# Conditioned transformer block: modulated RMS norm, 16-head attention and gated FFN

A Trainium2 kernel in raw Bass, and a series of changes to it. Each change is traced through the code, then its result is given.

The batch is cut into groups of four, and each `step(p, c, b, a)` runs up to four groups at different stages: the feed-forward window of `p` (the last two members of the group before it and its own first two), attention of `c`, raw scores and row maxima of `b`, and first norm with query, key and value projections of `a`. Every engine but sync walks the same slots from -2 to 20 in its own queue, and work of a group that passes slot 20 continues in the next step as `p`, at slot `s + SLOTS`. PSUM banks are shared: `pv[0]` holds value projections, the transposed maxima and attention outputs in turn, `pv[1]` also serves as `ffn_y`, and the score banks also take query, key and feed-forward products. Only semaphore counts order the engines, mostly written as a per-group total plus an index within the group.

## The inputs

The reference program's inputs, by name, type and shape:

~~~text
x: float32 [32, 128, 128]
cond_256: float32 [32, 32]
L0_cond_Wq: float32 [128, 128]
L0_cond_Wk: float32 [128, 128]
L0_cond_Wv: float32 [128, 128]
L0_cond_Wo: float32 [128, 128]
L0_cond_g1w: float32 [128, 32]
L0_cond_g1b: float32 [128]
L0_cond_b1w: float32 [128, 32]
L0_cond_b1b: float32 [128]
L0_cond_g2w: float32 [128, 32]
L0_cond_g2b: float32 [128]
L0_cond_b2w: float32 [128, 32]
L0_cond_b2b: float32 [128]
L0_cond_gate_w: float32 [512, 128]
L0_cond_hid_w: float32 [512, 128]
L0_cond_out_w: float32 [128, 512]
~~~

## The kernel

This version passes the check below.

~~~python
from contextlib import ExitStack
import concourse.bass as bass
from concourse import mybir
ALU = mybir.AluOpType
ACT = mybir.ActivationFunctionType
AX = mybir.AxisListType
F32 = mybir.dt.float32
F32R = mybir.dt.float32r
BF16 = mybir.dt.bfloat16
EPS = 1e-6
def bass_cond_transformer_block(
    nc: bass.Bass,
    x: bass.AP,
    cond: bass.AP,
    mod_w: bass.AP,
    mod_b: bass.AP,
    attn_w: bass.AP,
    ffn_in_w: bass.AP,
    ffn_out_w: bass.AP,
    out: bass.AP,
):
    L, B, D = x.shape
    DT = cond.shape[0]
    H = 16
    DH = D // H
    HC = ffn_out_w.shape[1]
    NB = 4
    G = B // NB
    W = NB * L
    HQ = 4
    CH = H // HQ
    NK = NB * CH
    NP = 4
    VW = 32
    PARTS = 3
    Q_PART = [0, 0, 0, 1, 1, 2]
    K_PART = [0, 1, 2, 0, 1, 0]
    ROWS = DH * len(Q_PART)
    RAW_ROWS = 96
    SHIFT = RAW_ROWS
    STK = 16 * 2 * len(Q_PART)
    SCALE = float(DH) ** -0.5
    assert D == 128 and L == 128 and W == 512 and B % (2 * NB) == 0 and H * DH == D and HC == 4
    PV_LAG = 2
    RAW_LAG = 3
    OT, TR4, NORM, TRO, OTC, WO, X1 = 5, 7, 8, 9, 10, 10, 11
    XT2, XN2, HI2 = 14, 14, 15
    MS_SLOT, XT1, XN1 = -2, 0, 0
    HI1 = 5
    V_SLOT, VC_SLOT = 16, 18
    Q_SLOT, QHI, QREST, QMID, QLO = 15, 16, 17, 18, 20
    K_SLOT, KHI, KREST, KMID, KLO = 16, 17, 18, 19, 20
    CT_SLOT, SHIFT_SLOT = 19, 19
    FFN_SLOT = -2
    FFN_LATE = 5
    FIRST_SLOT, LAST_SLOT = -2, 20
    SLOTS = LAST_SLOT - FIRST_SLOT + 1
    HALF = NB // 2
    ctx = ExitStack()
    with ctx:
        def sb(name, shape, dt=F32):
            return ctx.enter_context(nc.sbuf_tensor(name, shape, dt))
        def bank(name):
            return ctx.enter_context(nc.psum_tensor(name, [128, 512], F32))
        def sem(name):
            return ctx.enter_context(nc.semaphore(name))
        cond_s = sb("cond_s", [DT, B])
        mod_w_s = sb("mod_w_s", [DT, 4, D])
        mod_b_s = sb("mod_b_s", [D, 4])
        attn_w_s = sb("attn_w_s", [D, 4, D])
        ffn_in_s = sb("ffn_in_s", [D, 2, HC * 128])
        ffn_out_s = sb("ffn_out_s", [128, HC, D])
        qk_hi = sb("qk_hi", [D, 2, D], F32R)
        qk_lo = sb("qk_lo", [D, 2, D], F32R)
        ffn_hi = sb("ffn_hi", [D, 2, HC * 128], F32R)
        ffn_lo = sb("ffn_lo", [D, 2, HC * 128], F32R)
        mod = sb("mod", [D, 4, B])
        ident = sb("ident", [128, 128])
        mhalf = sb("mhalf", [128, NB])
        ones = sb("ones", [H * NB, L], BF16)
        x_s = sb("x_s", [L, B * D])
        sqx = sb("sqx", [L, NB, D])
        sq1 = sb("sq1", [L, NB])
        ms1 = sb("ms1", [L, NB])
        inv1 = sb("inv1", [L, NB])
        xs1 = sb("xs1", [L, NB, D])
        xn1 = sb("xn1", [D, NB, L])
        xn1_hi = sb("xn1_hi", [D, W], F32R)
        xn1_lo = sb("xn1_lo", [D, W], F32R)
        qp = sb("qp", [D, PARTS, W], BF16)
        kp = sb("kp", [D, PARTS, W], BF16)
        q_rest = sb("q_rest", [D, W])
        k_rest = sb("k_rest", [D, W])
        qs = [sb(f"qs{u}", [128, H, W], BF16) for u in range(2)]
        ks = [sb(f"ks{u}", [128, H, W], BF16) for u in range(2)]
        va = [sb(f"va{u}", [L, NB, H, VW]) for u in range(2)]
        nmax = sb("nmax", [L, 128])
        shift = sb("shift", [H * NB, 2, L], BF16)
        p_s = sb("p_s", [L, NP, HQ * L])
        ot_s = sb("ot_s", [128, 2, CH * L])
        rden = sb("rden", [L, H])
        o_s = sb("o_s", [L, D])
        oT_s = sb("oT_s", [D, L])
        x1 = sb("x1", [L, NB, D])
        sqx1 = sb("sqx1", [L, NB, D])
        ms2 = sb("ms2", [L, NB])
        inv2 = sb("inv2", [L, NB])
        xs2 = sb("xs2", [L, NB, D])
        xn2 = sb("xn2", [D, NB, L])
        xn2_hi = sb("xn2_hi", [D, 2, NB, L], F32R)
        xn2_lo = sb("xn2_lo", [D, 2, NB, L], F32R)
        th = sb("th", [128, 2, W])
        gated = sb("gated", [128, W])
        hT = sb("hT", [128, 2, W])
        resid = sb("resid", [L, 2, NB, D])
        score = [bank("score0"), bank("score1")]
        gate_up = [bank("gate"), bank("up")]
        pv = [bank("pv0"), bank("pv1")]
        ffn_y = pv[1]
        tok = bank("tok")
        small = bank("small")
        def ffn_banks(ch):
            return score if ch == 1 else gate_up
        s_x = [sem("s_xin0"), sem("s_xin1")]
        s_xrest = sem("s_xrest")
        s_modw, s_attnw, s_ffnin, s_ffnout = sem("s_modw"), sem("s_attnw"), sem("s_ffnin"), sem("s_ffnout")
        s_stack = [sem("s_stack0"), sem("s_stack1")]
        s_shiftrow = [sem("s_shiftrow0"), sem("s_shiftrow1")]
        s_out = sem("s_out")
        s_ident0, s_ident, s_mhalf, s_va0, s_ones = (sem("s_ident0"), sem("s_ident"), sem("s_mhalf"), sem("s_va0"),
                                                     sem("s_ones"))
        s_onerows = sem("s_onerows")
        s_zeroq, s_zerok = [sem("s_zeroq0"), sem("s_zeroq1")], [sem("s_zerok0"), sem("s_zerok1")]
        s_modp, s_mod, s_whi, s_wlo = sem("s_modp"), sem("s_mod"), sem("s_whi"), sem("s_wlo")
        s_sq1 = sem("s_sq1")
        s_ms1, s_inv1, s_xs1, s_xt1, s_xn1, s_hi1, s_lo1 = (sem("s_ms1"), sem("s_inv1"), sem("s_xs1"), sem("s_xt1"),
                                                            sem("s_xn1"), sem("s_hi1"), sem("s_lo1"))
        s_v, s_va = sem("s_v"), sem("s_va")
        s_q, s_qhi, s_qrest, s_qmid, s_qlo = sem("s_q"), sem("s_qhi"), sem("s_qrest"), sem("s_qmid"), sem("s_qlo")
        s_k, s_khi, s_krest, s_kmid, s_klo = sem("s_k"), sem("s_khi"), sem("s_krest"), sem("s_kmid"), sem("s_klo")
        s_raw, s_max, s_maxT, s_shi, s_slo = sem("s_raw"), sem("s_max"), sem("s_maxT"), sem("s_shi"), sem("s_slo")
        s_score, s_exp, s_pv, s_ot, s_tr4, s_rden = (sem("s_score"), sem("s_exp"), sem("s_pv"), sem("s_ot"),
                                                     sem("s_tr4"), sem("s_rden"))
        s_o, s_oTp, s_oT, s_wo, s_x1 = sem("s_o"), sem("s_oTp"), sem("s_oT"), sem("s_wo"), sem("s_x1")
        s_ms2, s_inv2, s_xs2, s_xt2, s_xn2, s_hi2, s_lo2 = (sem("s_ms2"), sem("s_inv2"), sem("s_xs2"), sem("s_xt2"),
                                                            sem("s_xn2"), sem("s_hi2"), sem("s_lo2"))
        s_gate, s_up, s_tanh, s_gated, s_h, s_y, s_resid, s_fin = (
            sem("s_gate"), sem("s_up"), sem("s_tanh"), sem("s_gated"), sem("s_h"), sem("s_y"), sem("s_resid"),
            sem("s_fin"))
        def num(g):
            return g[0] * 2 + g[1]
        def plus(g, n):
            return (g[0] + (g[1] + n) // 2, (g[1] + n) % 2)
        def cols(g):
            return bass.ds(num(g) * W, W)
        def places(w):
            if isinstance(w[0], int):
                return {0: (HALF, NB), G: (0, HALF)}.get(num(w), (0, NB))
            return 0, NB
        def window_cols(w):
            p0, p1 = places(w)
            return bass.ds(num(w) * W + (p0 - HALF) * D, (p1 - p0) * D)
        def in_window(g, b):
            return (g[1] + (b >= HALF)) % 2, (b + HALF) % NB
        def run_steps(eng, step):
            last = (G // 2 - 1, 1)
            step(None, None, None, (0, 0))
            step(None, None, None, (0, 1))
            step(None, None, (0, 0), None)
            step(None, (0, 0), (0, 1), (1, 0))
            step((0, 0), (0, 1), (1, 0), (1, 1))
            with eng.Fori(1, G // 2 - 1) as i:
                for u in range(2):
                    step(plus((i, u), -1), (i, u), plus((i, u), 1), plus((i, u), 2))
            step(plus(last, -2), plus(last, -1), last, None)
            step(plus(last, -1), last, None, None)
            step(last, None, None, None, late=(G // 2, 0))
        def in_slot(p, c, s):
            return ([] if p is None else [(p, s + SLOTS)]) + ([] if c is None else [(c, s)])
        def windows(p, c, late):
            return ([(p, FFN_SLOT)] if p is not None else []) + (
                [(late, FFN_LATE)] if late is not None else [])
        block = ctx.enter_context(nc.Block())
        @block.sync
        def _(sp):
            def ahead(value):
                return value if isinstance(value, int) else sp.compute_val(value)
            def stack_rows(g, n, dst, parts, part_of, part, ready):
                sp.wait_ge(ready, n)
                for r in range(len(part_of)):
                    if part_of[r] == part:
                        sp.dma_start(dst[g[1]][DH * r:DH * r + DH, :, :].rearrange("d h w -> d (h w)"),
                                     parts[:, part, :]).then_inc(s_stack[g[1]], 16)
            def step(p, c, b, a, late=None):
                stores = []
                for w, _ in windows(p, c, late):
                    p0, p1 = places(w)
                    stores.append((ahead(num(w) * W + (p0 - HALF) * D), (p1 - p0) * D, ahead(num(w) + 1)))
                if c is not None:
                    scores_before, scores_done = ahead(NK * num(c)), ahead(NK * (num(c) + 1))
                if b is not None:
                    b_done = ahead(num(b) + 1)
                if a is not None:
                    a_done = ahead(num(a) + 1)
                for at, width, done in stores:
                    sp.wait_ge(s_fin, done)
                    sp.dma_start(out.rearrange("l b d -> l (b d)")[:, bass.ds(at, width)],
                                 x_s[:, bass.ds(at, width)]).then_inc(s_out, 16)
                if b is not None:
                    if c is not None:
                        sp.wait_ge(s_score, scores_before)
                    sp.wait_ge(s_shi, b_done)
                    sp.dma_start(qs[b[1]][SHIFT:SHIFT + 1, :, :].rearrange("d h w -> d (h w)"),
                                 shift[:, 0, :]).then_inc(s_shiftrow[b[1]], 16)
                    sp.wait_ge(s_slo, b_done)
                    sp.dma_start(qs[b[1]][SHIFT + 1:SHIFT + 2, :, :].rearrange("d h w -> d (h w)"),
                                 shift[:, 1, :]).then_inc(s_shiftrow[b[1]], 16)
                if a is not None:
                    if c is not None:
                        sp.wait_ge(s_score, scores_done)
                    else:
                        sp.wait_ge(s_zeroq[a[1]], 1)
                        sp.wait_ge(s_zerok[a[1]], 1)
                    stack_rows(a, a_done, qs, qp, Q_PART, 0, s_qhi)
                    stack_rows(a, a_done, qs, qp, Q_PART, 1, s_qmid)
                    stack_rows(a, a_done, ks, kp, K_PART, 0, s_khi)
                    stack_rows(a, a_done, ks, kp, K_PART, 1, s_kmid)
                    stack_rows(a, a_done, qs, qp, Q_PART, 2, s_qlo)
                    stack_rows(a, a_done, ks, kp, K_PART, 2, s_klo)
            x_cols = x.rearrange("l b d -> l (b d)")
            sp.dma_start(x_s[:, 0:W], x_cols[:, 0:W]).then_inc(s_x[0], 16)
            sp.dma_start(attn_w_s[:], attn_w).then_inc(s_attnw, 16)
            sp.dma_start(x_s[:, W:2 * W], x_cols[:, W:2 * W]).then_inc(s_x[1], 16)
            sp.dma_start(ffn_in_s[:], ffn_in_w).then_inc(s_ffnin, 16)
            sp.dma_start(ffn_out_s[:], ffn_out_w).then_inc(s_ffnout, 16)
            sp.dma_start(x_s[:, 2 * W:], x_cols[:, 2 * W:]).then_inc(s_xrest, 16)
            run_steps(sp, step)
            sp.wait_ge(s_out, 16 * (G + 1))
        @block.tensor
        def _(pe):
            def split_product(dst, w_hi, w_lo, v_hi, v_lo):
                pe.matmul(dst, w_hi, v_hi, start=True, stop=False)
                pe.matmul(dst, w_hi, v_lo, start=False, stop=False)
                return pe.matmul(dst, w_lo, v_hi, start=False, stop=True)
            def a_transpose(g, c, b):
                pe.wait_ge(s_xs1, num(g) + 1)
                pe.wait_ge(s_xn1, NB * num(g) + b)
                if c is not None and b == 0:
                    pe.wait_ge(s_x1, NB * num(c))
                if c is not None and b == 3:
                    pe.wait_ge(s_x1, NB * num(c) + 1)
                pe.transpose(small[:, 0:L], xs1[:, b, :], ident[:]).then_inc(s_xt1, 1)
            def a_values(g, c):
                pe.wait_ge(s_xn1, NB * (num(g) + 1))
                pe.wait_ge(s_va, num(g))
                if c is not None:
                    pe.wait_ge(s_ot, NB * num(c) + 3)
                for b in range(NB):
                    mm = pe.matmul(pv[0][:, b * L:(b + 1) * L], xn1[:, b, :], attn_w_s[:, 2, :], start=True, stop=True)
                mm.then_inc(s_v, 1)
            def a_query(g, c):
                if c is not None:
                    pe.wait_ge(s_exp, NK * (num(c) + 1) - 1)
                else:
                    pe.wait_ge(s_qrest, num(g))
                pe.wait_ge(s_lo1, 2 * (num(g) + 1))
                split_product(score[0][:], qk_hi[:, 0, :], qk_lo[:, 0, :], xn1_hi[:], xn1_lo[:]).then_inc(s_q, 1)
            def a_key(g, c):
                if c is not None:
                    pe.wait_ge(s_exp, NK * (num(c) + 1))
                else:
                    pe.wait_ge(s_krest, num(g))
                split_product(score[1][:], qk_hi[:, 1, :], qk_lo[:, 1, :], xn1_hi[:], xn1_lo[:]).then_inc(s_k, 1)
            def b_raw(g, p, k):
                b, ch = k // CH, k % CH
                if k == 0:
                    pe.wait_ge(s_stack[g[1]], STK * (g[0] + 1))
                    if p is not None:
                        pe.wait_ge(s_h, HC * (num(p) + 1))
                if k >= 2:
                    pe.wait_ge(s_max, NK * num(g) + k - 1)
                for j in range(HQ):
                    h = ch * HQ + j
                    mm = pe.matmul(gate_up[k % 2][:, j * L:(j + 1) * L], qs[g[1]][0:RAW_ROWS, h, b * L:(b + 1) * L],
                                   ks[g[1]][0:RAW_ROWS, h, b * L:(b + 1) * L], start=True, stop=True)
                mm.then_inc(s_raw, 1)
            def b_maxT(g, c):
                pe.wait_ge(s_max, NK * (num(g) + 1))
                pe.wait_ge(s_va, min(num(g) + 2, G) if isinstance(g[0], int) else num(g) + 2)
                if c is not None:
                    pe.wait_ge(s_ot, NB * num(c) + 3)
                pe.transpose(pv[0][:, 0:L], nmax[:], ident[:]).then_inc(s_maxT, 1)
            def c_scores(g, p, k):
                b, ch = k // CH, k % CH
                if k == 0:
                    pe.wait_ge(s_shiftrow[g[1]], 32 * (g[0] + 1))
                    pe.wait_ge(s_exp, NK * num(g))
                    ready = min(num(g) + 2, G) if isinstance(g[0], int) else num(g) + 2
                    pe.wait_ge(s_qrest, ready)
                    pe.wait_ge(s_krest, ready)
                    if p is not None:
                        pe.wait_ge(s_h, HC * num(p) + 2)
                if k >= 2:
                    pe.wait_ge(s_exp, NK * num(g) + k - 1)
                for j in range(HQ):
                    h = ch * HQ + j
                    mm = pe.matmul(score[k % 2][:, j * L:(j + 1) * L], ks[g[1]][:, h, b * L:(b + 1) * L],
                                   qs[g[1]][:, h, b * L:(b + 1) * L], start=True, stop=True)
                mm.then_inc(s_score, 1)
            def c_pv(g, p, k):
                b, ch = k // CH, k % CH
                if k == 0:
                    pe.wait_ge(s_va, num(g) + 1)
                    pe.wait_ge(s_slo, num(g) + 1)
                    pe.wait_ge(s_ot, NB * num(g))
                if k == CH and p is not None:
                    pe.wait_ge(s_fin, num(p) + 1)
                if ch == 0 and b >= 2:
                    pe.wait_ge(s_ot, NB * num(g) + b - 1)
                pe.wait_ge(s_exp, NK * num(g) + k + 1)
                for j in range(HQ):
                    h = ch * HQ + j
                    mm = pe.matmul(pv[b % 2][VW * j:VW * j + VW, ch * L:(ch + 1) * L], va[g[1]][:, b, h, :],
                                   p_s[:, k % NP, j * L:(j + 1) * L], start=True, stop=True)
                mm.then_inc(s_pv, 1)
            def c_tr4(g, b):
                pe.wait_ge(s_ot, NB * num(g) + b + 1)
                pe.wait_ge(s_o, NB * num(g) + b)
                pe.wait_ge(s_xn2, NB * num(g) + max(b - 1, 0))
                for ch in range(CH):
                    mm = pe.transpose(tok[:, ch * 128:(ch + 1) * 128], ot_s[:, b % 2, ch * L:(ch + 1) * L], ident[:])
                mm.then_inc(s_tr4, 1)
            def c_tro(g, b, a):
                pe.wait_ge(s_o, NB * num(g) + b + 1)
                pe.wait_ge(s_x1, NB * num(g) + b)
                if a is not None and b < 2:
                    pe.wait_ge(s_xn1, NB * num(a) + b + 3)
                pe.transpose(small[:, 0:L], o_s[:], ident[:]).then_inc(s_oTp, 1)
            def c_wo(g, b):
                pe.wait_ge(s_oT, NB * num(g) + b + 1)
                pe.matmul(small[:, L:2 * L], oT_s[:], attn_w_s[:, 3, :], start=True, stop=True).then_inc(s_wo, 1)
            def d_xt2(g, b):
                pe.wait_ge(s_xs2, NB * num(g) + b + 1)
                pe.wait_ge(s_o, NB * num(g) + min(b + 2, NB))
                pe.wait_ge(s_xn2, NB * num(g) + b)
                pe.transpose(tok[:, 0:L], xs2[:, b, :], ident[:]).then_inc(s_xt2, 1)
            def d_gate_up(w, c, ch):
                if ch == 0:
                    if isinstance(w[0], int):
                        pe.wait_ge(s_lo2, min(NB * num(w) + HALF, NB * G))
                        b_done = min(num(w) + 2, G)
                    else:
                        pe.wait_ge(s_lo2, NB * num(w) + HALF)
                        b_done = num(w) + 2
                    pe.wait_ge(s_max, NK * b_done)
                    pe.wait_ge(s_h, HC * num(w))
                elif ch == 1:
                    ready = min(num(w) + 3, G) if isinstance(w[0], int) else num(w) + 3
                    pe.wait_ge(s_qrest, ready)
                    pe.wait_ge(s_krest, ready)
                    pe.wait_ge(s_exp, min(NK * (num(w) + 1), NK * G) if isinstance(w[0], int) else NK * (num(w) + 1))
                    pe.wait_ge(s_h, HC * num(w))
                else:
                    before = {2: 0, 3: 2}[ch]
                    pe.wait_ge(s_gated, HC * num(w) + before + 1)
                p0, p1 = places(w)
                cs, ns = slice(ch * 128, ch * 128 + 128), slice(p0 * L, p1 * L)
                hi, lo = (x[:, w[1], p0:p1, :].rearrange("d b l -> d (b l)") for x in (xn2_hi, xn2_lo))
                gate, up = ffn_banks(ch)
                split_product(gate[:, ns], ffn_hi[:, 0, cs], ffn_lo[:, 0, cs], hi, lo).then_inc(s_gate, 1)
                if ch > 1:
                    pe.wait_ge(s_h, HC * num(w) + before + 1)
                split_product(up[:, ns], ffn_hi[:, 1, cs], ffn_lo[:, 1, cs], hi, lo).then_inc(s_up, 1)
            def d_out(w, ch):
                if ch == 0:
                    pe.wait_ge(s_ot, min(NB * (num(w) + 1), NB * G) if isinstance(w[0], int) else NB * (num(w) + 1))
                    pe.wait_ge(s_fin, num(w))
                pe.wait_ge(s_h, HC * num(w) + ch + 1)
                p0, p1 = places(w)
                for p in range(p0, p1):
                    mm = pe.matmul(ffn_y[:, p * D:(p + 1) * D], hT[:, ch % 2, p * L:(p + 1) * L], ffn_out_s[:, ch, :],
                                   start=(ch == 0 and p == p0), stop=(ch == HC - 1), skip_group_check=True)
                mm.then_inc(s_y, 1)
            def step(p, c, b, a, late=None):
                for s in range(FIRST_SLOT, LAST_SLOT + 1):
                    for w, first in windows(p, c, late):
                        if 0 <= s - first < HC:
                            d_gate_up(w, c, s - first)
                        if 0 <= s - first - 1 < HC:
                            d_out(w, s - first - 1)
                    if c is not None and 0 <= s < NK:
                        c_scores(c, p, s)
                    if c is not None and 0 <= s - PV_LAG < NK:
                        c_pv(c, p, s - PV_LAG)
                    if b is not None and 0 <= s - RAW_LAG < NK:
                        b_raw(b, p, s - RAW_LAG)
                    if a is not None and s in range(XT1, XT1 + 4 * NB, 4):
                        a_transpose(a, c, (s - XT1) // 4)
                    if a is not None and s == V_SLOT:
                        a_values(a, c)
                    for g, at in in_slot(p, c, s):
                        for n in range(NB):
                            if at == 4 * n + TR4:
                                c_tr4(g, n)
                            if at == 4 * n + TRO:
                                c_tro(g, n, a)
                            if at == 4 * n + WO:
                                c_wo(g, n)
                            if at == 4 * n + XT2:
                                d_xt2(g, n)
                    if b is not None and s == CT_SLOT:
                        b_maxT(b, c)
                    if a is not None and s == Q_SLOT:
                        a_query(a, c)
                    if a is not None and s == K_SLOT:
                        a_key(a, c)
            pe.wait_ge(s_modw, 48)
            for i in range(4):
                mm = pe.matmul(small[:, i * B:(i + 1) * B], mod_w_s[:, i, :], cond_s[:], start=True, stop=True)
            mm.then_inc(s_modp, 1)
            pe.wait_ge(s_mod, 4)
            pe.wait_ge(s_ident, 1)
            pe.wait_ge(s_attnw, 16)
            pe.wait_ge(s_ffnout, 16)
            pe.wait_ge(s_wlo, 2)
            pe.wait_ge(s_onerows, 64)
            run_steps(pe, step)
        @block.scalar
        def _(act):
            def a_norm(g, b):
                act.wait_ge(s_xt1, NB * num(g) + b + 1)
                if b == 0:
                    act.wait_ge(s_v, num(g))
                    act.wait_ge(s_lo1, 2 * num(g))
                act.activation(xn1[:, b, :], small[:, 0:L], ACT.Identity,
                               scale=mod[:, 0, bass.ds(num(g) * NB + b, 1)],
                               bias=mod[:, 1, bass.ds(num(g) * NB + b, 1)]).then_inc(s_xn1, 1)
            def a_values(g, c):
                act.wait_ge(s_v, num(g) + 1)
                if c is not None:
                    act.wait_ge(s_pv, NK * (num(c) + 1))
                act.activation(va[g[1]][:, :, :, 0:DH].rearrange("l b h d -> l (b h) d"),
                               pv[0][:].rearrange("l (n d) -> l n d", d=DH), ACT.Copy).then_inc(s_va, 1)
            def a_high(g, ready, src, dst, done):
                act.wait_ge(ready, num(g) + 1)
                before = plus(g, -1)
                if not (isinstance(g[0], int) and num(g) == 0):
                    act.wait_ge(s_stack[before[1]], STK * (before[0] + 1))
                act.activation(dst[:, 0, :], src[:], ACT.Copy).then_inc(done, 1)
            def a_middle(g, ready, rest, dst, done):
                act.wait_ge(ready, num(g) + 1)
                act.activation(dst[:, 1, :], rest[:], ACT.Copy).then_inc(done, 1)
            def c_exp(g, k):
                act.wait_ge(s_score, NK * num(g) + k + 1)
                if k == 0:
                    act.wait_ge(s_pv, NK * num(g))
                if k >= NP:
                    act.wait_ge(s_pv, NK * num(g) + k - NP + 1)
                act.activation(p_s[:, k % NP, :], score[k % 2][:], ACT.Exp, scale=SCALE).then_inc(s_exp, 1)
            def c_ot(g, b):
                act.wait_ge(s_pv, NK * num(g) + CH * (b + 1))
                if b >= 2:
                    act.wait_ge(s_tr4, NB * num(g) + b - 1)
                else:
                    act.wait_ge(s_tr4, NB * num(g))
                act.activation(ot_s[:, b % 2, :], pv[b % 2][:], ACT.Copy).then_inc(s_ot, 1)
            def c_oT(g, b):
                act.wait_ge(s_oTp, NB * num(g) + b + 1)
                act.wait_ge(s_wo, NB * num(g) + b)
                act.activation(oT_s[:], small[:, 0:L], ACT.Copy).then_inc(s_oT, 1)
            def d_norm(g, b):
                act.wait_ge(s_xt2, NB * num(g) + b + 1)
                act.wait_ge(s_lo2, NB * num(g))
                act.activation(xn2[:, b, :], tok[:, 0:L], ACT.Identity,
                               scale=mod[:, 2, bass.ds(num(g) * NB + b, 1)],
                               bias=mod[:, 3, bass.ds(num(g) * NB + b, 1)]).then_inc(s_xn2, 1)
            def d_tanh(w, ch):
                act.wait_ge(s_gate, HC * num(w) + ch + 1)
                if ch < 2:
                    act.wait_ge(s_gated, HC * num(w))
                else:
                    act.wait_ge(s_gated, HC * num(w) + ch - 1)
                ns = slice(places(w)[0] * L, places(w)[1] * L)
                act.activation(th[:, ch % 2, ns], ffn_banks(ch)[0][:, ns], ACT.Tanh, scale=0.5).then_inc(s_tanh, 1)
            def step(p, c, b, a, late=None):
                for s in range(FIRST_SLOT, LAST_SLOT + 1):
                    for w, first in windows(p, c, late):
                        if 0 <= s - first < HC:
                            d_tanh(w, s - first)
                    for g, at in in_slot(p, c, s):
                        for n in range(NB):
                            if at == 4 * n + OTC:
                                c_oT(g, n)
                    if c is not None and 0 <= s < NK:
                        c_exp(c, s)
                    for g, at in in_slot(p, c, s):
                        for n in range(NB):
                            if at == 4 * n + OT:
                                c_ot(g, n)
                            if at == 4 * n + XN2:
                                d_norm(g, n)
                    if a is not None and s in range(XN1, XN1 + 4 * NB, 4):
                        a_norm(a, (s - XN1) // 4)
                    if a is not None and s == VC_SLOT:
                        a_values(a, c)
                    if a is not None and s == QHI:
                        a_high(a, s_q, score[0], qp, s_qhi)
                    if a is not None and s == QMID:
                        a_middle(a, s_qrest, q_rest, qp, s_qmid)
                    if a is not None and s == KHI:
                        a_high(a, s_k, score[1], kp, s_khi)
                    if a is not None and s == KMID:
                        a_middle(a, s_krest, k_rest, kp, s_kmid)
            act.dma_start(mod_w_s[:], mod_w).then_inc(s_modw, 16)
            act.dma_start(cond_s[:], cond).then_inc(s_modw, 16)
            act.dma_start(mod_b_s[:], mod_b).then_inc(s_modw, 16)
            act.wait_ge(s_ones, 1)
            for u in range(2):
                act.wait_ge(s_zerok[u], 1)
                for row in (SHIFT, SHIFT + 1):
                    act.dma_start(ks[u][row:row + 1, :, :].rearrange("d h w -> d (h w)"), ones[:]).then_inc(s_onerows, 16)
            act.wait_ge(s_mod, 4)
            act.wait_ge(s_va0, 4)
            run_steps(act, step)
        @block.vector
        def _(dve):
            def a_mean(g, c):
                if c is None:
                    dve.wait_ge(s_x[g[1]], 16)
                else:
                    dve.wait_ge(s_xrest, 16)
                dve.wait_ge(s_ms1, num(g))
                for b in range(NB):
                    xb = x_s[:, bass.ds(num(g) * W + b * D, D)]
                    dve.scalar_tensor_tensor(out=sqx[:, b, :], in0=xb, scalar=1.0 / D, in1=xb, op0=ALU.mult, op1=ALU.mult,
                                             accum_out=sq1[:, b:b + 1]).then_inc(s_sq1, 1)
                dve.wait_ge(s_sq1, NB * (num(g) + 1))
                dve.tensor_scalar(ms1[:], sq1[:], EPS, None, ALU.add).then_inc(s_ms1, 1)
            def a_hi(g, n):
                dve.wait_ge(s_xn1, NB * num(g) + 2 * n + 2)
                if n == 0:
                    dve.wait_ge(s_k, num(g))
                    dve.wait_ge(s_lo1, 2 * num(g))
                dve.tensor_copy(xn1_hi[:, 2 * n * L:2 * (n + 1) * L],
                                xn1[:, 2 * n:2 * n + 2, :].rearrange("d b l -> d (b l)")).then_inc(s_hi1, 1)
            def a_rest(g, src, parts, rest, high, lowest, done):
                dve.wait_ge(high, num(g) + 1)
                dve.wait_ge(lowest, num(g))
                dve.tensor_tensor(rest[:], src[:], parts[:, 0, :], ALU.subtract).then_inc(done, 1)
            def b_max(g, k):
                b, ch = k // CH, k % CH
                dve.wait_ge(s_raw, NK * num(g) + k + 1)
                if k == 0:
                    dve.wait_ge(s_maxT, num(g))
                heads = nmax[:, ch * HQ * NB:(ch + 1) * HQ * NB].rearrange("l (j b) -> l j b", b=NB)
                dve.tensor_reduce(heads[:, :, b], gate_up[k % 2][:].rearrange("l (j m) -> l j m", j=HQ),
                                  AX.X, ALU.max, negate=True).then_inc(s_max, 1)
            def b_shift(g):
                dve.wait_ge(s_maxT, num(g) + 1)
                before = plus(g, -1)
                if not (isinstance(g[0], int) and num(g) == 0):
                    dve.wait_ge(s_shiftrow[before[1]], 32 * (before[0] + 1))
                dve.tensor_copy(shift[:, 0, :], pv[0][0:H * NB, 0:L]).then_inc(s_shi, 1)
                dve.wait_ge(s_shi, num(g) + 1)
                dve.tensor_tensor(shift[:, 1, :], pv[0][0:H * NB, 0:L], shift[:, 0, :],
                                  ALU.subtract).then_inc(s_slo, 1)
            def c_norm(g, b):
                dve.wait_ge(s_tr4, NB * num(g) + b + 1)
                heads = tok[:].rearrange("l (h v) -> l h v", v=VW)
                dve.reciprocal(rden[:], heads[:, :, DH]).then_inc(s_rden, 1)
                dve.wait_ge(s_rden, NB * num(g) + b + 1)
                dve.wait_ge(s_oTp, NB * num(g) + b)
                dve.tensor_tensor(o_s[:].rearrange("l (h d) -> l h d", h=H), heads[:, :, 0:DH],
                                  rden[:].unsqueeze(2).to_broadcast([L, H, DH]), ALU.mult).then_inc(s_o, 1)
            def c_x1(g, b):
                dve.wait_ge(s_wo, NB * num(g) + b + 1)
                if b == 0:
                    dve.wait_ge(s_resid, 2 * num(g))
                dve.tensor_tensor(x1[:, b, :], small[:, L:2 * L], x_s[:, bass.ds(num(g) * W + b * D, D)],
                                  ALU.add).then_inc(s_x1, 1)
                dve.wait_ge(s_x1, NB * num(g) + b + 1)
                dve.wait_ge(s_ms2, NB * num(g))
                dve.tensor_tensor_reduce(sqx1[:, b, :], x1[:, b, :], x1[:, b, :], 1.0 / D, EPS, ALU.mult, ALU.add,
                                         ms2[:, b:b + 1]).then_inc(s_ms2, 1)
            def d_hi(g, b):
                dve.wait_ge(s_xn2, NB * num(g) + b + 1)
                if b == HALF:
                    dve.wait_ge(s_up, HC * num(g))
                    dve.wait_ge(s_lo2, NB * num(g) + HALF)
                u, p = in_window(g, b)
                dve.tensor_copy(xn2_hi[:, u, p, :], xn2[:, b, :]).then_inc(s_hi2, 1)
            def d_hidden(w, ch):
                ns = slice(places(w)[0] * L, places(w)[1] * L)
                dve.wait_ge(s_tanh, HC * num(w) + ch + 1)
                dve.wait_ge(s_h, HC * num(w) + ch)
                dve.scalar_tensor_tensor(out=gated[:, ns], in0=th[:, ch % 2, ns], scalar=1.0, in1=ffn_banks(ch)[0][:, ns],
                                         op0=ALU.add, op1=ALU.mult).then_inc(s_gated, 1)
                dve.wait_ge(s_up, HC * num(w) + ch + 1)
                dve.wait_ge(s_gated, HC * num(w) + ch + 1)
                if ch < 2:
                    dve.wait_ge(s_y, HC * num(w))
                else:
                    dve.wait_ge(s_y, HC * num(w) + ch - 1)
                dve.scalar_tensor_tensor(out=hT[:, ch % 2, ns], in0=gated[:, ns], scalar=0.5, in1=ffn_banks(ch)[1][:, ns],
                                         op0=ALU.mult, op1=ALU.mult).then_inc(s_h, 1)
            def d_final(w):
                p0, p1 = places(w)
                dve.wait_ge(s_y, HC * (num(w) + 1))
                if isinstance(w[0], int) and num(w) == G:
                    dve.wait_ge(s_resid, 2 * G)
                else:
                    dve.wait_ge(s_resid, 2 * num(w) + 1)
                dve.tensor_tensor(x_s[:, window_cols(w)], ffn_y[:, p0 * D:p1 * D],
                                  resid[:, w[1], p0:p1, :].rearrange("l b d -> l (b d)"), ALU.add).then_inc(s_fin, 1)
            def step(p, c, b, a, late=None):
                for s in range(FIRST_SLOT, LAST_SLOT + 1):
                    if a is not None and s == MS_SLOT:
                        a_mean(a, c)
                    for w, first in windows(p, c, late):
                        if 0 <= s - first < HC:
                            d_hidden(w, s - first)
                        if s == first + HC:
                            d_final(w)
                    for g, at in in_slot(p, c, s):
                        for n in range(NB):
                            if at == 4 * n + NORM:
                                c_norm(g, n)
                            if at == 4 * n + X1:
                                c_x1(g, n)
                            if at == 4 * n + HI2:
                                d_hi(g, n)
                    if b is not None and 0 <= s - RAW_LAG < NK:
                        b_max(b, s - RAW_LAG)
                    if a is not None and s in (HI1, HI1 + 8):
                        a_hi(a, (s - HI1) // 8)
                    if b is not None and s == SHIFT_SLOT:
                        b_shift(b)
                    if a is not None and s == QREST:
                        a_rest(a, score[0], qp, q_rest, s_qhi, s_qlo, s_qrest)
                    if a is not None and s == KREST:
                        a_rest(a, score[1], kp, k_rest, s_khi, s_klo, s_krest)
            dve.memset(qs[0][:].bitcast(F32), 0.0).then_inc(s_zeroq[0], 1)
            dve.memset(ones[:], 1.0).then_inc(s_ones, 1)
            dve.wait_ge(s_modp, 1)
            dve.wait_ge(s_modw, 48)
            for i in range(4):
                dve.tensor_scalar(mod[:, i, :], small[:, i * B:(i + 1) * B], mod_b_s[:, i:i + 1], None,
                                  ALU.add).then_inc(s_mod, 1)
            dve.wait_ge(s_attnw, 16)
            dve.tensor_copy(qk_hi[:], attn_w_s[:, 0:2, :]).then_inc(s_whi, 1)
            dve.wait_ge(s_mhalf, 2)
            dve.wait_ge(s_ffnin, 16)
            dve.tensor_copy(ffn_hi[:], ffn_in_s[:]).then_inc(s_whi, 1)
            run_steps(dve, step)
        @block.gpsimd
        def _(pool):
            def a_inv(g):
                pool.wait_ge(s_ms1, num(g) + 1)
                pool.wait_ge(s_xs1, num(g))
                pool.tensor_tensor(inv1[:], ms1[:], mhalf[:], ALU.pow).then_inc(s_inv1, 1)
            def a_scale(g):
                pool.wait_ge(s_inv1, num(g) + 1)
                pool.wait_ge(s_xt1, NB * num(g))
                pool.tensor_tensor(xs1[:], x_s[:, cols(g)].rearrange("l (b d) -> l b d", b=NB),
                                   inv1[:].unsqueeze(2).to_broadcast([L, NB, D]), ALU.mult).then_inc(s_xs1, 1)
            def a_lo(g, n):
                pool.wait_ge(s_hi1, 2 * num(g) + n + 1)
                if n == 0:
                    pool.wait_ge(s_k, num(g))
                at = slice(2 * n * L, 2 * (n + 1) * L)
                pool.tensor_tensor(xn1_lo[:, at], xn1[:, 2 * n:2 * n + 2, :].rearrange("d b l -> d (b l)"),
                                   xn1_hi[:, at].bitcast(F32), ALU.subtract).then_inc(s_lo1, 1)
            def a_lowest(g, rest, parts, mid, done):
                pool.wait_ge(mid, num(g) + 1)
                before = plus(g, -1)
                if not (isinstance(g[0], int) and num(g) == 0):
                    pool.wait_ge(s_stack[before[1]], STK * (before[0] + 1))
                pool.tensor_tensor(parts[:, 2, :], rest[:], parts[:, 1, :], ALU.subtract).then_inc(done, 1)
            def d_inv(g, b):
                pool.wait_ge(s_ms2, NB * num(g) + b + 1)
                pool.wait_ge(s_xs2, NB * num(g))
                pool.tensor_tensor(inv2[:, b:b + 1], ms2[:, b:b + 1], mhalf[:, 0:1], ALU.pow).then_inc(s_inv2, 1)
            def d_scale(g, b):
                pool.wait_ge(s_inv2, NB * num(g) + b + 1)
                pool.wait_ge(s_xt2, NB * num(g))
                pool.tensor_tensor(xs2[:, b, :], x1[:, b, :], inv2[:, b:b + 1].to_broadcast([L, D]),
                                   ALU.mult).then_inc(s_xs2, 1)
            def d_lo(g, b):
                pool.wait_ge(s_hi2, NB * num(g) + b + 1)
                if b == HALF:
                    pool.wait_ge(s_up, HC * num(g))
                u, p = in_window(g, b)
                pool.tensor_tensor(xn2_lo[:, u, p, :], xn2[:, b, :], xn2_hi[:, u, p, :].bitcast(F32),
                                   ALU.subtract).then_inc(s_lo2, 1)
            def d_resid(g, b):
                pool.wait_ge(s_x1, NB * num(g) + b + HALF)
                if b == HALF:
                    pool.wait_ge(s_fin, num(g))
                u, p = in_window(g, b)
                pool.tensor_tensor(resid[:, u, p:p + HALF, :], x1[:, b:b + HALF, :],
                                   x_s[:, bass.ds(num(g) * W + b * D, HALF * D)].rearrange("l (b d) -> l b d", b=HALF),
                                   ALU.add).then_inc(s_resid, 1)
            def step(p, c, b, a, late=None):
                for s in range(FIRST_SLOT, LAST_SLOT + 1):
                    for g, at in in_slot(p, c, s):
                        for n in range(NB):
                            if at == 4 * n + X1:
                                d_inv(g, n)
                                d_scale(g, n)
                            if at == 4 * n + HI2:
                                d_lo(g, n)
                            if at == 4 * n + X1 + 2 and n % HALF == HALF - 1:
                                d_resid(g, n + 1 - HALF)
                    if a is not None and s == MS_SLOT:
                        a_inv(a)
                        a_scale(a)
                    if a is not None and s in (HI1, HI1 + 8):
                        a_lo(a, (s - HI1) // 8)
                    if a is not None and s == QLO:
                        a_lowest(a, q_rest, qp, s_qmid, s_qlo)
                    if a is not None and s == KLO:
                        a_lowest(a, k_rest, kp, s_kmid, s_klo)
            pool.memset(ident[:], 0.0).then_inc(s_ident0, 1)
            pool.memset(mhalf[:], -0.5).then_inc(s_mhalf, 1)
            pool.memset(nmax[:], 0.0).then_inc(s_mhalf, 1)
            pool.memset(ks[0][:].bitcast(F32), 0.0).then_inc(s_zerok[0], 1)
            pool.wait_ge(s_ident0, 1)
            pool.affine_select(out=ident[:], in_=ident[:], compare_op=ALU.not_equal, fill=1.0, base=0,
                               pattern=[[-1, 128]], channel_multiplier=1).then_inc(s_ident, 1)
            pool.memset(qs[1][:].bitcast(F32), 0.0).then_inc(s_zeroq[1], 1)
            pool.memset(ks[1][:].bitcast(F32), 0.0).then_inc(s_zerok[1], 1)
            pool.wait_ge(s_whi, 1)
            pool.tensor_tensor(qk_lo[:], attn_w_s[:, 0:2, :], qk_hi[:].bitcast(F32), ALU.subtract).then_inc(s_wlo, 1)
            for u in range(2):
                pool.memset(va[u][:], 0.0).then_inc(s_va0, 1)
                pool.wait_ge(s_va0, 2 * u + 1)
                pool.memset(va[u][:, :, :, DH:DH + 1], 1.0).then_inc(s_va0, 1)
            pool.wait_ge(s_whi, 2)
            pool.tensor_tensor(ffn_lo[:], ffn_in_s[:], ffn_hi[:].bitcast(F32), ALU.subtract).then_inc(s_wlo, 1)
            pool.wait_ge(s_mhalf, 2)
            run_steps(pool, step)
def kernel(x, cond_256, L0_cond_Wq, L0_cond_Wk, L0_cond_Wv, L0_cond_Wo, L0_cond_g1w, L0_cond_g1b, L0_cond_b1w,
           L0_cond_b1b, L0_cond_g2w, L0_cond_g2b, L0_cond_b2w, L0_cond_b2b, L0_cond_gate_w, L0_cond_hid_w,
           L0_cond_out_w):
    import numpy as np
    import concourse.bacc as bacc
    from concourse.bass_utils import run_bass_kernel_spmd
    heads, dim = 16, 128
    x, cond = np.asarray(x), np.asarray(cond_256)
    wq, wk, wv, wo = (np.asarray(w) for w in (L0_cond_Wq, L0_cond_Wk, L0_cond_Wv, L0_cond_Wo))
    def dim_head(w):
        return w.reshape(heads, dim // heads, dim).transpose(1, 0, 2).reshape(dim, dim)
    hid = np.asarray(L0_cond_gate_w).shape[0]
    arrays = {
        "x": x.transpose(1, 0, 2),
        "cond": cond.T,
        "mod_w": np.stack([np.asarray(w).T for w in (L0_cond_g1w, L0_cond_b1w, L0_cond_g2w, L0_cond_b2w)], axis=1),
        "mod_b": np.stack([np.asarray(b) for b in (L0_cond_g1b, L0_cond_b1b, L0_cond_g2b, L0_cond_b2b)], axis=1),
        "attn_w": np.stack([dim_head(wq).T, dim_head(wk).T, wv.T, wo.T], axis=1),
        "ffn_in_w": np.stack([np.asarray(L0_cond_gate_w).T, np.asarray(L0_cond_hid_w).T], axis=1),
        "ffn_out_w": np.asarray(L0_cond_out_w).T.reshape(hid // 128, 128, dim).transpose(1, 0, 2),
    }
    arrays = {f"in_{n}": np.ascontiguousarray(a) for n, a in arrays.items()}
    nc = bacc.Bacc("TRN2", target_bir_lowering=False, num_devices=1)
    aps = [nc.dram_tensor(n, a.shape, mybir.dt.from_np(a.dtype), kind="ExternalInput").ap() for n, a in arrays.items()]
    batch, length, _ = x.shape
    out = nc.dram_tensor("out_y", (length, batch, dim), F32, kind="ExternalOutput").ap()
    bass_cond_transformer_block(nc, *aps, out)
    r = run_bass_kernel_spmd(nc, [arrays], core_ids=[0])
    return np.ascontiguousarray(r.results[0]["out_y"].transpose(1, 0, 2))
~~~

## The check

Each version is built for the chip and then run in the instruction-level simulator with its race detector on. The run must end, and the outputs must be finite and agree with the reference within bounds. A version can fail by a data race (a PSUM bank conflict among them), a semaphore race, a deadlock, NaN or inf, wrong values, a read of memory that it has not written, or a refusal by the build. The simulator fills memory that was never written with NaN and refuses most reads of bytes that still belong to an earlier tile.

## Change 1, to the kernel above

~~~diff
--- before.py
+++ after.py
@@ -47,9 +47,9 @@
     XT2, XN2, HI2 = 14, 14, 15
     MS_SLOT, XT1, XN1 = -2, 0, 0
     HI1 = 5
-    V_SLOT, VC_SLOT = 16, 18
-    Q_SLOT, QHI, QREST, QMID, QLO = 15, 16, 17, 18, 20
-    K_SLOT, KHI, KREST, KMID, KLO = 16, 17, 18, 19, 20
+    V_SLOT, VC_SLOT = 20, 20
+    Q_SLOT, QHI, QREST, QMID, QLO = 15, 16, 18, 19, 20
+    K_SLOT, KHI, KREST, KMID, KLO = 16, 18, 19, 20, 20
     CT_SLOT, SHIFT_SLOT = 19, 19
     FFN_SLOT = -2
     FFN_LATE = 5
@@ -250,11 +250,11 @@
                 if c is not None and b == 3:
                     pe.wait_ge(s_x1, NB * num(c) + 1)
                 pe.transpose(small[:, 0:L], xs1[:, b, :], ident[:]).then_inc(s_xt1, 1)
-            def a_values(g, c):
+            def a_values(g, b):
                 pe.wait_ge(s_xn1, NB * (num(g) + 1))
                 pe.wait_ge(s_va, num(g))
-                if c is not None:
-                    pe.wait_ge(s_ot, NB * num(c) + 3)
+                if b is not None:
+                    pe.wait_ge(s_slo, num(b) + 1)
                 for b in range(NB):
                     mm = pe.matmul(pv[0][:, b * L:(b + 1) * L], xn1[:, b, :], attn_w_s[:, 2, :], start=True, stop=True)
                 mm.then_inc(s_v, 1)
@@ -286,8 +286,9 @@
                 mm.then_inc(s_raw, 1)
             def b_maxT(g, c):
                 pe.wait_ge(s_max, NK * (num(g) + 1))
-                pe.wait_ge(s_va, min(num(g) + 2, G) if isinstance(g[0], int) else num(g) + 2)
-                if c is not None:
+                if c is None:
+                    pe.wait_ge(s_va, 2)
+                else:
                     pe.wait_ge(s_ot, NB * num(c) + 3)
                 pe.transpose(pv[0][:, 0:L], nmax[:], ident[:]).then_inc(s_maxT, 1)
             def c_scores(g, p, k):
@@ -386,18 +387,19 @@
                     for w, first in windows(p, c, late):
                         if 0 <= s - first < HC:
                             d_gate_up(w, c, s - first)
-                        if 0 <= s - first - 1 < HC:
-                            d_out(w, s - first - 1)
                     if c is not None and 0 <= s < NK:
                         c_scores(c, p, s)
                     if c is not None and 0 <= s - PV_LAG < NK:
                         c_pv(c, p, s - PV_LAG)
+                    for w, first in windows(p, c, late):
+                        if 0 <= s - first - 1 < HC:
+                            d_out(w, s - first - 1)
                     if b is not None and 0 <= s - RAW_LAG < NK:
                         b_raw(b, p, s - RAW_LAG)
                     if a is not None and s in range(XT1, XT1 + 4 * NB, 4):
                         a_transpose(a, c, (s - XT1) // 4)
                     if a is not None and s == V_SLOT:
-                        a_values(a, c)
+                        a_values(a, b)
                     for g, at in in_slot(p, c, s):
                         for n in range(NB):
                             if at == 4 * n + TR4:
@@ -616,11 +618,6 @@
                 for s in range(FIRST_SLOT, LAST_SLOT + 1):
                     if a is not None and s == MS_SLOT:
                         a_mean(a, c)
-                    for w, first in windows(p, c, late):
-                        if 0 <= s - first < HC:
-                            d_hidden(w, s - first)
-                        if s == first + HC:
-                            d_final(w)
                     for g, at in in_slot(p, c, s):
                         for n in range(NB):
                             if at == 4 * n + NORM:
@@ -629,6 +626,11 @@
                                 c_x1(g, n)
                             if at == 4 * n + HI2:
                                 d_hi(g, n)
+                    for w, first in windows(p, c, late):
+                        if 0 <= s - first < HC:
+                            d_hidden(w, s - first)
+                        if s == first + HC:
+                            d_final(w)
                     if b is not None and 0 <= s - RAW_LAG < NK:
                         b_max(b, s - RAW_LAG)
                     if a is not None and s in (HI1, HI1 + 8):
~~~

The change moves the value projection and its copy to slot 20 behind `b_maxT`, delays several query and key split slots, replaces or narrows waits on `s_ot` and `s_va`, and reorders `d_out` and `d_hidden` within a slot. Two things are to be checked: whether `pv[0]` is copied into `va` before the next `c_pv` overwrites it, and whether the new queue orders leave no cycle of waits.

In a step, `b` is group `c`+1 and `a` is `c`+2. Let m be the next `c`. At slot 19 `b_maxT` for m waits for `s_ot` of the last `c_ot` read of `pv[0]`; without `c` it waits for `s_va` 2, the copies of groups 0 and 1. At slot 20 `a_values` for m+1 waits for `s_slo` m+1, so `b_shift` has read. The copy of m+1 brings `s_va` to m+2, while `c_pv` awaits m+1. It also awaits `s_exp` 16m+1 from `c_exp(m, 0)`, queued behind that copy. The Trainium skill (PSUM — Partial Sum Buffer) calls the ScalarE queue strict FIFO, so the copy ends before `c_pv` writes.

At slot 0 `c_x1(p, 3)` and `d_hi(p, 2)` precede `d_hidden(p, 2)`. They need `c_wo` and `d_xt2` of slot -1, behind `d_out(p, 0)`, which needs `d_hidden(p, 0)` of slot -2. `c_scores` needs `s_h` from slot -1 and `c_pv(c, p, 0)` needs `c_exp(c, 0)`; neither needs the `d_out` calls now behind them. The query chain runs 15, 16, 18, 19, 20, the key chain 16, 18, 19, 20, 20, and `b_maxT`, `b_shift`, `a_values`, copy 19, 19, 20, 20. Each of these waits points backward, so no circle closes.

Verdict: it passes the check.

Result: the version passed the check.

## Change 2, to the kernel above

~~~diff
--- before.py
+++ after.py
@@ -286,8 +286,9 @@
                 mm.then_inc(s_raw, 1)
             def b_maxT(g, c):
                 pe.wait_ge(s_max, NK * (num(g) + 1))
-                pe.wait_ge(s_va, min(num(g) + 2, G) if isinstance(g[0], int) else num(g) + 2)
-                if c is not None:
+                if c is None:
+                    pe.wait_ge(s_va, 2)
+                else:
                     pe.wait_ge(s_ot, NB * num(c) + 3)
                 pe.transpose(pv[0][:, 0:L], nmax[:], ident[:]).then_inc(s_maxT, 1)
             def c_scores(g, p, k):
~~~

The change makes `b_maxT` wait on `s_va` only when `c` is `None`, with the fixed count 2, and otherwise on `s_ot` without `s_va`. Two things are to be checked: whether the scalar engine's copy of `pv[0]` into `va` has ended before the transpose of `nmax` writes `pv[0]`, and whether a count of 2 covers every value copy issued before the step without `c`.

Take the step with `c` = (0, 0), `b` = (0, 1), `a` = (1, 0). On the scalar engine `a_values` sits at `VC_SLOT` 18 and reads all 512 columns of `pv[0]` on 128 partitions. On the tensor engine `b_maxT` sits at `CT_SLOT` 19 and writes `pv[0][:, 0:L]`. It now awaits `s_max` 32, raised by the vector engine, and `s_ot` 3, raised by `c_ot(c, 2)` at slot 13. The latest scalar instruction that the tensor queue has awaited by then is `d_norm(c, 1)`: `c_tr4(c, 3)` asks for `s_xn2` 2. That instruction stands at slot 18 immediately ahead of the copy.

The count 2 does cover the step without `c`: those of groups 0 and 1 are the only copies issued by then. In every step with `c` the branch awaits no `s_va`, so where `a` is present too the transpose may write bank `pv[0]` while the copy reads it. The Trainium skill (PSUM — Partial Sum Buffer) makes two engines on one bank and quadrant a hardware collision with wrong data, so a chip is harmed too.

Verdict: it fails with a data race.

Result: the version failed with a data race.

~~~text
PsumBankConflict: PSUM bank conflict (core 0): PE WRITE(pv0) and the earlier Activation READ(pv0) both use PSUM bank 4, partitions 0-31, and nothing orders them: the earlier instruction is Activation instruction #57 and engine PE is only synchronized with Activation instructions through #56. Two engines may not access one 2048-byte PSUM bank within the same 32-partition quadrant at the same time, reads included and whether or not their bytes overlap (here partitions 0-127 on Activation and 0-127 on PE): the bank is one single-ported RAM per partition and the hardware does not arbitrate. On trn2 the NEFF runs to completion and NRT reports TRAINIUM_NC_ERROR_TYPE_PSUM_COLLISION (NRT_EXEC_COMPLETED_WITH_ERR, code 1004), a colliding read can return corrupted data and a colliding Activation or DVE write is mostly dropped; measured for every pairing of a PE write, an Activation read or write and a DVE read or write in one block, clean across quadrants and across banks. Order the two with a semaphore wait, or put them on different banks. (neuron-cc's scheduler fences such pairs, in a pass concourse does not run; Tile serializes the accesses to each PSUM bank.)
[cut]
~~~

## Change 3, to the kernel above

~~~diff
--- before.py
+++ after.py
@@ -310,7 +310,7 @@
             def c_pv(g, p, k):
                 b, ch = k // CH, k % CH
                 if k == 0:
-                    pe.wait_ge(s_va, num(g) + 1)
+                    pe.wait_ge(s_va, min(num(g) + 2, G) if isinstance(g[0], int) else num(g) + 2)
                     pe.wait_ge(s_slo, num(g) + 1)
                     pe.wait_ge(s_ot, NB * num(g))
                 if k == CH and p is not None:
@@ -616,11 +616,6 @@
                 for s in range(FIRST_SLOT, LAST_SLOT + 1):
                     if a is not None and s == MS_SLOT:
                         a_mean(a, c)
-                    for w, first in windows(p, c, late):
-                        if 0 <= s - first < HC:
-                            d_hidden(w, s - first)
-                        if s == first + HC:
-                            d_final(w)
                     for g, at in in_slot(p, c, s):
                         for n in range(NB):
                             if at == 4 * n + NORM:
@@ -629,6 +624,11 @@
                                 c_x1(g, n)
                             if at == 4 * n + HI2:
                                 d_hi(g, n)
+                    for w, first in windows(p, c, late):
+                        if 0 <= s - first < HC:
+                            d_hidden(w, s - first)
+                        if s == first + HC:
+                            d_final(w)
                     if b is not None and 0 <= s - RAW_LAG < NK:
                         b_max(b, s - RAW_LAG)
                     if a is not None and s in (HI1, HI1 + 8):
~~~

The change raises the `s_va` count that `c_pv` awaits at `k == 0` by one group, clamped to `G`, and moves `d_hidden` and `d_final` behind `c_norm`, `c_x1` and `d_hi` in each vector slot. Two things are to be checked: whether `c_x1` and `d_hi` wait on nothing that needs the `d_hidden` now behind them, and whether the raised `s_va` count is reachable at every `c_pv`.

For `p` the slot index is `s + 23`, so `c_x1(p, 3)` and `d_hi(p, 2)`, both at 23, share slot 0 with `d_hidden(p, 2)`. No other `c_norm`, `c_x1` or `d_hi` shares a slot with the loop: its slots are -2 to 2, and 5 to 9 for `late`. `c_x1(p, 3)` awaits `s_wo` from `c_wo` at tensor slot -1. `d_hi(p, 2)` awaits `s_xn2` from `d_norm` at scalar slot -1, fed by `d_xt2` at tensor slot -1. Ahead of these on the tensor queue stands `d_out(p, 0)`, which needs `s_h` of `d_hidden(p, 0)` at slot -2, earlier on the vector queue. Nothing reaches back to `d_hidden(p, 2)`.

`c_pv` for group m now awaits `s_va` m+2. That count is the copy of group m+1, which was `a` in the preceding step, at scalar slot 18. `b_maxT` for group m, at tensor slot 19 of the preceding step, awaits the identical `min(num(g) + 2, G)` expression, so the tensor queue has passed this count already. For group 0 it is 2, met by the first two steps; for the last group the clamp gives `G`.

Verdict: it passes the check.

Result: the version passed the check.

## Change 4, on top of change 1

~~~diff
--- before.py
+++ after.py
@@ -311,7 +311,7 @@
             def c_pv(g, p, k):
                 b, ch = k // CH, k % CH
                 if k == 0:
-                    pe.wait_ge(s_va, num(g) + 1)
+                    pe.wait_ge(s_va, min(num(g) + 2, G) if isinstance(g[0], int) else num(g) + 2)
                     pe.wait_ge(s_slo, num(g) + 1)
                     pe.wait_ge(s_ot, NB * num(g))
                 if k == CH and p is not None:
~~~

The change raises the `s_va` count that `c_pv` awaits at `k == 0` from `num(g) + 1` to `num(g) + 2`, clamped to `G` in the unrolled steps. Two things are to be checked: whether the value copy that brings `s_va` to this count depends on no later tensor instruction, and whether the count covers the last copy out of `pv[0]` before `c_pv` writes there.

Let m be the group of `c_pv`. The count m+2 is reached by the scalar copy of group m+1, which was `a` in the preceding step at `VC_SLOT` 20. That copy awaits `s_v` m+2, from `a_values` at tensor slot 20 of the preceding step, and `s_pv` 16m, from the `c_pv` calls that end at slot 17 of it. `a_values` awaits `s_slo` m+1, from `b_shift` behind `b_maxT` at slot 19. All these tensor instructions stand ahead of `c_pv(m)` in the queue, so the wait can be met. For group 0 the count 2 comes from the first two steps; for groups `G`-2 and `G`-1 the clamp asks for `G`, the total of copies.

In the middle steps `pv[0]` receives the maxima of m, then the values of m+1, then the attention output of m. `s_slo` m+1 shows that `b_shift` has read the maxima. `s_va` m+2 counts the copies of groups 0 to m+1, so the last copy has ended. `s_ot` 4m covers the `c_ot` reads of the earlier groups. Every reader of the bank is behind an awaited count when `c_pv` writes.

Verdict: it passes the check.

Result: the version passed the check.

## Change 5, on top of change 4

~~~diff
--- before.py
+++ after.py
@@ -618,6 +618,11 @@
                 for s in range(FIRST_SLOT, LAST_SLOT + 1):
                     if a is not None and s == MS_SLOT:
                         a_mean(a, c)
+                    for w, first in windows(p, c, late):
+                        if 0 <= s - first < HC:
+                            d_hidden(w, s - first)
+                        if s == first + HC:
+                            d_final(w)
                     for g, at in in_slot(p, c, s):
                         for n in range(NB):
                             if at == 4 * n + NORM:
~~~

The change adds a second copy of the loop that calls `d_hidden` and `d_final`, ahead of the `c_norm`, `c_x1` and `d_hi` calls, and keeps the existing one behind them. Two things are to be checked: whether `s_gated`, `s_h` and `s_fin` rise by the amounts that their waits assume, and whether `gated`, `hT` and `x_s` are written only when their readers and sources permit.

The waits assume four `s_gated`, four `s_h` and one `s_fin` per window; with two loops a window adds 8, 8 and 2. For window 0, `c_scores` asks for `s_h` 2 so that `d_hidden(w, 1)` has read the score banks, yet both calls for channel 0 already supply 2. Likewise the store of window 1 asks for `s_fin` 2, which window 0 now reaches alone. This is a second fault, harmful on a chip.

The first call for channel 0 at slot -2 writes `gated`, then reads it to write `hT`, and that reading instruction adds the first `s_h`. At this slot `p` is at index 21, where no `c_norm`, `c_x1` or `d_hi` falls, so the second call follows directly. It writes `gated[:, ns]` after waiting for `s_h` at `HC * num(w) + ch` = 0, which holds without the increment of the reader. In the version it starts from, the next writer is channel 1 and awaits 1. The write is therefore unordered with the preceding read of `gated`. It is the duplicate's first instruction, ahead of any extra count, so this race is met first.

Verdict: it fails with a data race.

Result: the version failed with a data race.

~~~text
RaceCondition: Single-core race (core 0)
WRITE(gated) without proper synchronization with prior op READ(gated) which is DVE instruction #97, but this WRITE is only synchronized with DVE instructions through #96.
Prior Instruction I-4203 : DVE TensorScalarPtr wait:S[s_y]>=0 out=[dt.float32@hT_set+256:[[1024, 128], [1, 256]]] in=[dt.float32@gated_set+256:[[512, 128], [1, 256]], 0.5, dt.float32@up_set+256:[[512, 128], [1, 256]]] op0=AluOpType.mult reverse0=False op1=AluOpType.mult reverse1=False apply_transpose=False is_tensor_scalar_addr=False is_scalar_tensor_tensor=True is_tensor_tensor_scan=False negate_second_output=False  update:S[s_h]++1
[cut]
~~~

## Change 6, to the kernel above

~~~diff
--- before.py
+++ after.py
@@ -250,11 +250,11 @@
                 if c is not None and b == 3:
                     pe.wait_ge(s_x1, NB * num(c) + 1)
                 pe.transpose(small[:, 0:L], xs1[:, b, :], ident[:]).then_inc(s_xt1, 1)
-            def a_values(g, c):
+            def a_values(g, b):
                 pe.wait_ge(s_xn1, NB * (num(g) + 1))
                 pe.wait_ge(s_va, num(g))
-                if c is not None:
-                    pe.wait_ge(s_ot, NB * num(c) + 3)
+                if b is not None:
+                    pe.wait_ge(s_slo, num(b) + 1)
                 for b in range(NB):
                     mm = pe.matmul(pv[0][:, b * L:(b + 1) * L], xn1[:, b, :], attn_w_s[:, 2, :], start=True, stop=True)
                 mm.then_inc(s_v, 1)
~~~

The change renames the second parameter of the tensor engine's `a_values` to `b` and replaces its wait on `s_ot` with one on `s_slo`, leaving the call `a_values(a, c)` as it was. Two things are to be checked: whether `c_ot` has finished reading `pv[0]` before `a_values` overwrites it, and whether the awaited `s_slo` count, for the argument passed, needs no later tensor instruction.

`c_ot(c, 2)` on the scalar engine, slot 13, is the last attention read of `pv[0]`; it brings `s_ot` to 4·`num(c)`+3. The tensor engine's `a_values` writes the bank at `V_SLOT` 16 and itself no longer asks for this count. At slot 15 of the same queue `c_tr4(c, 2)` waits for `s_ot` at `NB * num(g) + b + 1`, which is the same 4·`num(c)`+3. The Trainium skill (PSUM — Partial Sum Buffer) states that MATMULs start and complete in program order, so the projection writes only after that wait and hence after the read. Where `a_values` runs with `c` `None`, no `c_ot` has run.

The call passes `c`, so the new wait is for `s_slo` `num(c)`+1, evaluated before the `for b` loop reuses the name. `b_shift` for group `c` ran when that group was `b`, in the preceding step, behind the `b_maxT` of that step. `c_pv(c, p, 0)` at tensor slot 2 has already awaited the same `s_slo` count. The wait at slot 16 is therefore met when it is reached and needs no later tensor instruction.

Verdict: it passes the check.

Result: the version passed the check.
